# Two attention layers, one with rotary embedding, each followed by an FFN

A Trainium2 kernel in Tile, and a series of changes to it. Each change is traced through the code, then its result is given.

The kernel keeps four batches of 1024 rows in SBUF and runs an attention layer, an FFN, a latent attention layer with rotary embedding, and the FFN again. Attention walks 256 steps, each covering 128 queries of one pair of heads: TensorE writes scores to PSUM, ScalarE takes exponentials, VectorE transposes 32x32 blocks into `T`, and sixteen block DMAs complete the transpose in `pT`. `weigh` multiplies `pT` by the values for two steps at a time, the sums are multiplied by the reciprocal totals that travelled in `pT`, and `project` adds the result to `xs`. Preparation of later pairs is filed as pieces under step numbers, and that of the first pair runs as a prologue. Tile orders every reader after its writers and hands out the slots of each tag, from one to six.

## The inputs

The reference program's inputs, by name, type and shape:

~~~text
L0_attn_a_x: float32 [4, 1024, 256]
L0_attn_a_kernel: float32 [3, 16, 256, 64]
L0_attn_a_WO: float32 [1, 1024, 256]
L0_attn_b_w_down_q: float32 [128, 256]
L0_attn_b_w_down_kv: float32 [128, 256]
L0_attn_b_w_up_q: float32 [1024, 128]
L0_attn_b_w_up_k: float32 [1024, 128]
L0_attn_b_w_up_v: float32 [1024, 128]
L0_attn_b_w_out: float32 [256, 1024]
L0_attn_b_ln_scale: float32 [256]
L0_attn_b_ln_bias: float32 [256]
L0_ffn_w1: float32 [256, 1024]
L0_ffn_b1: float32 [1024]
L0_ffn_w2: float32 [1024, 256]
L0_ffn_b2: float32 [256]
~~~

## The kernel

This version passes the check below.

~~~python
from contextlib import ExitStack
import concourse.bass as bass
import concourse.tile as tile
from concourse import mybir
from concourse.bass import ts
from concourse.masks import make_identity
from concourse._compat import with_exitstack
F32 = mybir.dt.float32
AF = mybir.ActivationFunctionType
ALU = mybir.AluOpType
AX = mybir.AxisListType
PSUM = bass.MemoryType.PSUM
P = 128
B, S, D = 4, 1024, 256
H, DH = 16, 64
F = 1024
NC = D // P
NT = S // P
NF = F // P
QB = 512
NQB = S // QB
TQ = QB // P
SQ = 32
NG = P // SQ
HB = 2
NHB = NT // HB
LAG = 4
NK = 2 * NT + 1
SENT = NG * HB * NK * SQ
POOL_DMA = 5
EPS = 1e-5
@with_exitstack
def hybrid_block_kernel(
    ctx: ExitStack,
    tc: tile.TileContext,
    x, wqkv_a, wo_a, wdq, wdkv, wuq, wuk, wuv, wo_b, ln_s, ln_b, w1, b1, w2, b2,
    rope_cos, rope_sin, out,
):
    nc = tc.nc
    ctx.enter_context(tc.manual_schedule())
    const = ctx.enter_context(tc.tile_pool(name="const", bufs=1))
    small = ctx.enter_context(tc.tile_pool(name="small", bufs=6))
    ps_sc = ctx.enter_context(tc.tile_pool(name="ps_sc", bufs=3, space=PSUM))
    ps_mm = ctx.enter_context(tc.tile_pool(name="ps_mm", bufs=2, space=PSUM))
    pool = lambda name, bufs: ctx.enter_context(tc.tile_pool(name=name, bufs=bufs))
    pp, tp, ptp, otp, tmp = pool("p", 2), pool("T", 2), pool("pT", 2), pool("oT", 1), pool("tmp", 1)
    lowp, highp, xnp, rp = pool("low", 2), pool("high", 2), pool("xn", 1), pool("rope", 2)
    qkp, vp, wp, wop = pool("qk", 2), pool("v", 2), pool("wp", 2), pool("wo", 2)
    xv = x.rearrange("(b t p) d -> b p t d", p=P, t=NT)
    ov = out.rearrange("(b t p) d -> b p t d", p=P, t=NT)
    xs = [const.tile([P, NT, D], F32, tag=f"x{b}", name=f"x{b}") for b in range(B)]
    for h in range(NQB):
        nc.sync.dma_start(xs[0][:, ts(h, TQ), :], xv[0, :, ts(h, TQ), :])
    ident = const.tile([P, P], F32, name="ident")
    make_identity(nc, ident)
    eps = const.tile([P, 1], F32, name="eps")
    nc.vector.memset(eps, EPS)
    b1_sb = const.tile([P, NF], F32, name="b1_sb")
    lns_sb = const.tile([P, NC], F32, name="lns_sb")
    lnb_sb = const.tile([P, NC], F32, name="lnb_sb")
    w1_sb = const.tile([P, NC, F], F32, name="w1_sb")
    w2_sb = const.tile([P, NF, D], F32, name="w2_sb")
    b2_sb = const.tile([P, D], F32, name="b2_sb")
    wd_sb = const.tile([P, 2, NC, P], F32, name="wd_sb")
    cos_sb = const.tile([P, S], F32, name="cos_sb")
    sin_sb = const.tile([P, S], F32, name="sin_sb")
    def load_rest():
        for b in range(1, B):
            nc.sync.dma_start(xs[b], xv[b])
        nc.gpsimd.dma_start(w1_sb, w1.rearrange("(c p) f -> p c f", p=P))
        nc.gpsimd.dma_start(w2_sb, w2.rearrange("(c p) d -> p c d", p=P))
        nc.gpsimd.dma_start(b2_sb, b2.partition_broadcast(P))
        for i, w in enumerate((wdq, wdkv)):
            nc.gpsimd.dma_start(wd_sb[:, i], w.rearrange("(c p) r -> p c r", p=P))
        for j in range(2):
            nc.gpsimd.dma_start(cos_sb[j * DH : (j + 1) * DH, :], rope_cos)
            nc.gpsimd.dma_start(sin_sb[j * DH : (j + 1) * DH, :], rope_sin)
        nc.gpsimd.dma_start(b1_sb, b1.rearrange("(c p) -> p c", p=P))
        nc.gpsimd.dma_start(lns_sb, ln_s.rearrange("(c p) -> p c", p=P))
        nc.gpsimd.dma_start(lnb_sb, ln_b.rearrange("(c p) -> p c", p=P))
    def scaling(name, blocks, again=False):
        where = {}
        for b, qb in blocks:
            for t in range(TQ):
                where[b, qb * TQ + t] = len(where)
        m = len(where)
        mv = const.tile([P, m, 2], F32, name=f"{name}_mv")
        rstd = const.tile([P, m], F32, name=f"{name}_rstd")
        shift = const.tile([P, m], F32, name=f"{name}_shift")
        more = const.tile([P, m], F32, name=f"{name}_more") if again else None
        def measure(b, t):
            stats = small.tile([P, 6], F32, tag="stats", name="stats")
            nc.vector.bn_stats(stats, xs[b][:, t, :])
            nc.vector.bn_aggr(mv[:, where[b, t], :], stats)
        def finish():
            nc.scalar.activation(rstd, mv[:, :, 1], AF.Sqrt, bias=eps)
            nc.vector.reciprocal(rstd, rstd)
            if again:
                nc.vector.tensor_mul(more, mv[:, :, 1], rstd)
                nc.vector.tensor_mul(more, more, rstd)
                nc.scalar.activation(more, more, AF.Sqrt, bias=eps)
                nc.vector.reciprocal(more, more)
            nc.vector.tensor_mul(shift, mv[:, :, 0], rstd)
            nc.vector.tensor_scalar_mul(shift, shift, -1.0)
        def get(b, t):
            i = slice(where[b, t], where[b, t] + 1)
            return shift[:, i], rstd[:, i], more[:, i] if again else None
        return measure, finish, {k: (lambda k=k: get(*k)) for k in where}
    def standardize(dst, src, shift, rstd):
        nc.scalar.activation(dst, src, AF.Identity, scale=rstd, bias=shift)
    def transposed(dst, src, c, affine=None):
        tr = ps_mm.tile([P, TQ, P], F32, tag="mm", name="tr")
        for t in range(TQ):
            nc.tensor.transpose(tr[:, t, :], src[:, t, ts(c, P)], ident)
        trf = tr.rearrange("p t q -> p (t q)")
        if affine is None:
            nc.scalar.copy(dst[:, c, :], trf)
        else:
            nc.scalar.activation(
                dst[:, c, :], trf, AF.Identity,
                scale=affine[0][:, c : c + 1], bias=affine[1][:, c : c + 1],
            )
    def paired(out, parts, first=True, last=True):
        for i, (lhsT, rhs) in enumerate(parts):
            for j in range(2):
                nc.tensor.matmul(
                    out[ts(j, DH)], lhsT[:, ts(j, DH)], rhs[j],
                    start=(first and i == 0), stop=(last and i == len(parts) - 1),
                )
    def attention(prep_batch, prep_pair, wo):
        pairs = [(b, pr) for b in range(B) for pr in range(NF)]
        steps = [(g, qs) for g in range(len(pairs)) for qs in range(NT)]
        n = len(steps)
        pieces, first = {}, []
        tiles, wos = {}, {}
        def load_out(g):
            wos[g] = wop.tile([P, D], F32, tag="wo", name="wo")
            nc.gpsimd.dma_start(wos[g], wo[ts(pairs[g][1], P), :])
        for g, (b, pr) in enumerate(pairs):
            for k, f in prep_batch(b) if pr == 0 else ():
                first.append(f) if g == 0 else pieces.setdefault(NT * g - 4 * NT + k, []).append(f)
            tiles[g], load, work = prep_pair(b, pr)
            if g < 2:
                first.insert(g, load)
            else:
                pieces.setdefault(NT * g - NT - 4, []).append(load)
            pieces.setdefault(NT * g - 1, []).append(lambda g=g: load_out(g))
            for k, f in work:
                first.append(f) if g == 0 else pieces.setdefault(NT * g - NT + k, []).append(f)
        av = {}
        sc, probs, total, T, pT, oT = {}, {}, {}, {}, {}, {}
        def scores(s):
            g, qs = steps[s]
            qT, kT = tiles[g]["qT"], tiles[g]["kT"]
            for j in range(2):
                sc[s, j] = ps_sc.tile([P, S], F32, tag="sc", name="sc")
            for m in range(S // 512):
                for j in range(2):
                    rows = slice(j * DH, (j + 1) * DH)
                    nc.tensor.matmul(
                        sc[s, j][:, ts(m, 512)], qT()[rows, ts(qs, P)], kT()[rows, ts(m, 512)],
                        start=True, stop=True,
                    )
        def exponentials(s, j):
            if j == 0:
                probs[s] = pp.tile([P, NK, NG, SQ], F32, tag="p", name="p")
                total[s] = small.tile([P, 2], F32, tag="total", name="total")
            nmax = small.tile([P, 1], F32, tag="nmax", name="nmax")
            nc.vector.tensor_reduce(nmax, sc[s, j], AX.X, ALU.max, negate=True)
            nc.scalar.activation(
                probs[s][:, ts(j, NT)].rearrange("p k c i -> p (k c i)"), sc.pop((s, j)), AF.Exp,
                bias=nmax, accum_out=total[s][:, j : j + 1],
            )
        def invert(s):
            t = total.pop(s)
            nc.vector.reciprocal(t, t)
            nc.scalar.copy(
                probs[s][:, 2 * NT].rearrange("p (j c) i -> p j (c i)", j=2),
                t.unsqueeze(2).to_broadcast([P, 2, DH]),
            )
        def turn(s):
            h, q = divmod(s, HB)
            if q == 0:
                T[h] = tp.tile([P, SENT], F32, tag="T", name="T").rearrange(
                    "p (c q k i) -> p c q k i", c=NG, q=HB, k=NK
                )
            nc.vector.transpose(
                T[h][:, :, q, :, :].rearrange("p c k i -> p k c i"), probs.pop(s)
            )
        squares = [(a, c) for a in range(NG) for c in range(NG)]
        def send(h, engine, which):
            if h not in pT:
                pT[h] = ptp.tile([P, SENT], F32, tag="pT", name="pT").rearrange(
                    "p (a q k i) -> p a q k i", a=NG, q=HB, k=NK
                )
            for a, c in which:
                engine.dma_start(pT[h][ts(c, SQ), a], T[h][ts(a, SQ), c])
        def weigh(h, part):
            v = tiles[HB * h // NT]["v"]()
            if part == 0:
                av[h] = ps_mm.tile([P, HB * P], F32, tag="mm", name="av")
            half = range(part * NT // 2, (part + 1) * NT // 2)
            paired(
                av[h], [(v[:, k], [pT[h][:, :, :, j * NT + k, :] for j in range(2)]) for k in half],
                first=(part == 0), last=(part == 1),
            )
            if part == 1:
                got = tmp.tile([P, HB * P], F32, tag="sums", name="sums")
                nc.scalar.copy(got, av.pop(h))
                oT[h] = otp.tile([P, HB * P], F32, tag="oT", name="oT")
                nc.gpsimd.tensor_tensor(
                    oT[h].rearrange("p (q a i) -> p a q i", a=NG, i=SQ),
                    got.rearrange("p (a q i) -> p a q i", a=NG, i=SQ),
                    pT.pop(h)[:, :, :, 2 * NT, :],
                    op=ALU.mult,
                )
        def project(h):
            g, t0 = divmod(HB * h, NT)
            b, pr = pairs[g]
            po = ps_mm.tile([P, HB, D], F32, tag="mm", name="po")
            for t in range(HB):
                paired(po[:, t, :], [(oT[h][:, ts(t, P)], [wos[g]] * 2)])
            oT.pop(h)
            got = tmp.tile([P, HB, D], F32, tag="tmp", name="got")
            nc.scalar.copy(got, po)
            xd = xs[b][:, t0 : t0 + HB, :]
            nc.gpsimd.tensor_add(xd, xd, got)
        def steps_with(others):
            for k, f in others:
                pieces.setdefault(k, []).append(f)
            for s in range(-1, n + LAG + 1):
                h, part = divmod(s - LAG, HB)
                ahead = 0 <= s + 1 < n
                if 0 <= s < n:
                    invert(s)
                if ahead:
                    scores(s + 1)
                    exponentials(s + 1, 0)
                if part == 0 and 0 <= s // HB - 1 < n // HB:
                    send(s // HB - 1, nc.gpsimd, squares[len(squares) - POOL_DMA :])
                    T.pop(s // HB - 1)
                if part == 0 and 0 <= h - 1 < n // HB:
                    project(h - 1)
                if 0 <= h < n // HB:
                    weigh(h, part)
                if ahead:
                    exponentials(s + 1, 1)
                if 0 <= s < n:
                    turn(s)
                if part == 1 and 0 <= s < n:
                    send(s // HB, nc.sync, squares[: len(squares) - POOL_DMA])
                for f in pieces.get(s, ()):
                    f()
        return first, steps_with
    blocks = [(b, qb) for b in range(B) for qb in range(NQB)]
    class Rows:
        def __init__(self, name, sets, again=False):
            self.finish, self.get, self.by = [], {}, {}
            for i, which in enumerate(sets):
                measure, finish, get = scaling(f"{name}{i}", which, again)
                self.finish.append(finish)
                self.get.update(get)
                self.by.update({k: measure for k in get})
        def measure(self, n, t):
            b, t = blocks[n][0], blocks[n][1] * TQ + t
            self.by[b, t](b, t)
        def factors(self, n, t):
            return self.get[blocks[n][0], blocks[n][1] * TQ + t]()
    def ffn(rows, store):
        xn, hT, gT, po = {}, {}, {}, {}
        def normed(n):
            b, qb = blocks[n]
            xn[n] = xnp.tile([P, TQ, D], F32, tag="xn", name="xn")
            for t in range(TQ):
                xt = xs[b][:, qb * TQ + t, :]
                standardize(xn[n][:, t, :], xt, *rows.factors(n, t)[:2])
                nc.gpsimd.tensor_add(xt, xt, b2_sb)
        def turned(n):
            hT[n] = lowp.tile([P, NC, QB], F32, tag="low", name="hT")
            for c in range(NC):
                transposed(hT[n], xn[n], c)
        def up(n, f):
            if f == 0:
                gT[n] = tp.tile([P, SENT], F32, tag="T", name="gT")[
                    :, : NF * QB
                ].rearrange("p (f q) -> p f q", f=NF)
            ph = ps_sc.tile([P, QB], F32, tag="sc", name="ph")
            for c in range(NC):
                nc.tensor.matmul(
                    ph, w1_sb[:, c, ts(f, P)], hT[n][:, c, :],
                    start=(c == 0), stop=(c == NC - 1),
                )
            nc.scalar.activation(gT[n][:, f, :], ph, AF.Gelu, bias=b1_sb[:, f : f + 1])
        def down(n, t):
            b, qb = blocks[n]
            if t % 2 == 0:
                po[n] = ps_mm.tile([P, 2, D], F32, tag="mm", name="po")
            for f in range(NF):
                nc.tensor.matmul(
                    po[n][:, t % 2, :], gT[n][:, f, ts(t, P)], w2_sb[:, f, :],
                    start=(f == 0), stop=(f == NF - 1),
                )
            if t % 2:
                t0 = qb * TQ + t - 1
                xd = xs[b][:, t0 : t0 + 2, :]
                nc.vector.tensor_add(xd, xd, po[n])
                if store:
                    nc.sync.dma_start(ov[b, :, t0 : t0 + 2, :], xd)
        return normed, turned, up, down
    def ffn_between(rows, store, n_steps, nxt=None, prologue=(), ramp=None):
        normed, turned, up, down = ffn(rows, store)
        prologue = list(prologue)
        n = n_steps
        ends = [(n - 20 + i, lambda i=i: rows.measure(i // TQ, i % TQ)) for i in range(2 * TQ)]
        ends += [(n - 2, lambda: rows.finish[0]()), (n - 2, lambda: normed(0)), (n - 1, lambda: turned(0))]
        ends += [(n - 1 + (0, 0, 0, 1, 2, 2, 3, 3)[f], lambda f=f: up(0, f)) for f in range(NF)]
        ends += [(n, lambda: normed(1))]
        ends += [(n + 1, lambda m=m, t=t: rows.measure(m, t)) for m in range(2, 6) for t in range(TQ)]
        ends += [(n + 2, lambda: rows.finish[1]()), (n + 3, lambda: turned(1)), (n + 4, lambda: down(0, 0))]
        def rest():
            for t in range(1, TQ):
                down(0, t)
            for m in range(1, len(blocks)):
                for f in range(NF):
                    up(m, f)
                    if f == 1 and m + 1 < len(blocks):
                        normed(m + 1)
                    if f == 2 and m == 1:
                        for i in range(2 * TQ):
                            rows.measure(6 + i // TQ, i % TQ)
                    if f == 3 and nxt:
                        for t in range(TQ):
                            nxt.measure(m - 1, t) if m <= 6 else None
                    if f == 4 and m == 3:
                        rows.finish[2]()
                        if nxt:
                            nxt.finish[0]()
                    for _ in range((0, 0, 0, 0, 1, 1, 2, 2)[m]):
                        if prologue:
                            prologue.pop(0)()
                if m + 1 < len(blocks):
                    turned(m + 1)
                    for t in range(TQ):
                        down(m, t)
            while prologue:
                prologue.pop(0)()
            if nxt:
                nxt.finish[1]()
            else:
                for t in range(TQ):
                    down(len(blocks) - 1, t)
        last = [(t - 1, lambda t=t: down(len(blocks) - 1, t)) for t in range(TQ)]
        if nxt:
            last += [
                (12 + 2 * i, lambda i=i: nxt.measure(6 + i // TQ, i % TQ)) for i in range(2 * TQ)
            ] + [(30, lambda: nxt.finish[2]())]
        return ends, rest, last
    def layer_a():
        scale_a = 1.0 / (DH * DH * H)
        hTs = {}
        rows = Rows("a", (blocks[:1], blocks[1:2], blocks[2:]))
        def batch_a(b):
            work = []
            for qb in range(NQB):
                k = {}
                def straight(t, b=b, k=k, qb=qb):
                    if t == 0 and b == 0:
                        for i in range(TQ):
                            rows.measure(qb, i)
                        rows.finish[qb]()
                    if t == 0:
                        k["xn"] = xnp.tile([P, TQ, D], F32, tag="xn", name="xn")
                    standardize(
                        k["xn"][:, t, :], xs[b][:, qb * TQ + t, :],
                        *rows.factors(NQB * b + qb, t)[:2],
                    )
                def turned(c, b=b, k=k, qb=qb):
                    if c == 0:
                        p, tag = ((lowp, "low"), (highp, "high"))[qb]
                        hTs[b, qb] = p.tile([P, NC, QB], F32, tag=tag, name="hT")
                    transposed(hTs[b, qb], k["xn"], c)
                work += [(10 * qb + t, lambda t=t, f=straight: f(t)) for t in range(TQ)]
                work += [(10 * qb + 5 + 2 * c, lambda c=c, f=turned: f(c)) for c in range(NC)]
            return work
        def pair_a(b, pr):
            made = {}
            def load():
                w = made["w"] = wp.tile([P, 3, NC, P], F32, tag="w", name="w")
                for i in (1, 0, 2):
                    nc.gpsimd.dma_start(
                        w[:, i], wqkv_a[i, :, ts(pr, P)].rearrange("(c p) f -> p c f", p=P)
                    )
            def qk(i, qb):
                name = ("qT", "kT")[i]
                if qb == 0:
                    made[name] = qkp.tile([P, S], F32, tag=name, name=name)
                pq = ps_mm.tile([P, QB], F32, tag="mm", name="pq")
                paired(pq, [
                    (made["w"][:, i, c, :], [hTs[b, qb][:, c, :]] * 2) for c in range(NC)
                ])
                dst = made[name][:, ts(qb, QB)]
                if i == 0:
                    nc.scalar.mul(dst, pq, scale_a)
                else:
                    nc.scalar.copy(dst, pq)
            def values(m):
                if m == 0:
                    made["v"] = vp.tile([P, NT, P], F32, tag="v", name="v")
                pv = ps_mm.tile([P, 2, P], F32, tag="mm", name="pv")
                for t in range(2):
                    qb, tt = divmod(2 * m + t, TQ)
                    paired(pv[:, t, :], [
                        (hTs[b, qb][:, c, ts(tt, P)], [made["w"][:, 2, c, :]] * 2)
                        for c in range(NC)
                    ])
                nc.scalar.copy(made["v"][:, ts(m, 2), :], pv)
            work = [(5 - 4 * i + 2 * qb, lambda i=i, qb=qb: qk(i, qb)) for i in (1, 0) for qb in range(NQB)]
            work += [(5 + 2 * m, lambda m=m: values(m)) for m in range(NT // 2)]
            return {name: lambda name=name: made[name] for name in ("qT", "kT", "v")}, load, work
        later = [(4 + i, lambda i=i: rows.measure(2 + i // TQ, i % TQ)) for i in range(6 * TQ)]
        later += [(4 + 6 * TQ, lambda: rows.finish[2]())]
        first, steps = attention(batch_a, pair_a, wo_a)
        return first, lambda others: steps(later + others)
    def layer_b(rows):
        scale_b = 1.0 / 8.0
        cs = {}
        def batch_b(b):
            work = []
            for qb in range(NQB):
                k = {}
                def first(t, b=b, k=k, qb=qb):
                    if t == 0:
                        if b:
                            k["x1"] = xnp.tile([P, TQ, D], F32, tag="xn", name="x1")
                        else:
                            k["x1"] = ptp.tile([P, SENT], F32, tag="pT", name="x1")[
                                :, : TQ * D
                            ].rearrange("p (t d) -> p t d", t=TQ)
                    xt = xs[b][:, qb * TQ + t, :]
                    standardize(k["x1"][:, t, :], xt, *rows.factors(NQB * b + qb, t)[:2])
                    nc.gpsimd.tensor_add(xt, xt, k["x1"][:, t, :])
                def second(t, b=b, k=k, qb=qb):
                    x1 = k["x1"][:, t, :]
                    nc.scalar.mul(x1, x1, rows.factors(NQB * b + qb, t)[2])
                def turned(c, k=k):
                    if c == 0:
                        k["hT"] = lowp.tile([P, NC, QB], F32, tag="low", name="hT")
                    transposed(k["hT"], k["x1"], c, affine=(lns_sb, lnb_sb))
                def down(i, k=k, qb=qb):
                    if qb == 0:
                        cs[b, i] = highp.tile([P, NC, QB], F32, tag="high", name=f"c{i}").rearrange(
                            "p c q -> p (c q)"
                        )
                    pc = ps_mm.tile([P, QB], F32, tag="mm", name="pc")
                    paired(pc, [(wd_sb[:, i, c, :], [k["hT"][:, c, :]] * 2) for c in range(NC)])
                    nc.scalar.copy(cs[b, i][:, ts(qb, QB)], pc)
                work += [(10 * qb + t, lambda t=t, f=first: f(t)) for t in range(TQ)]
                work += [(10 * qb + t + 2, lambda t=t, f=second: f(t)) for t in range(TQ)]
                work += [(10 * qb + 7 + 2 * c, lambda c=c, f=turned: f(c)) for c in range(NC)]
                work += [(3 * NT + 1 - 2 * i, lambda i=i, f=down: f(i)) for i in range(2)]
            return work
        def pair_b(b, pr):
            made = {}
            def load():
                w = made["w"] = wp.tile([P, 3, NC, P], F32, tag="w", name="w")[:, :, 0, :]
                for i, up in enumerate((wuq, wuk, wuv)):
                    nc.gpsimd.dma_start(w[:, i], up[:, ts(pr, P)])
            def qk(i, qb):
                pq = ps_mm.tile([P, QB], F32, tag="mm", name="pq")
                paired(pq, [(made["w"][:, i, :], [cs[b, i][:, ts(qb, QB)]] * 2)])
                straight = rp.tile([P, QB], F32, tag="straight", name="straight")
                made[i, qb] = straight
                nc.scalar.mul(straight, pq, (scale_b, 1.0)[i])
            def rotate(i, qb):
                name, cols = ("qT", "kT")[i], ts(qb, QB)
                if qb == 0:
                    made[name] = qkp.tile([P, S], F32, tag=name, name=name)
                straight, dst = made[i, qb], made[name][:, cols]
                nc.gpsimd.tensor_mul(dst, straight, cos_sb[:, cols])
                nc.gpsimd.tensor_mul(straight, straight, sin_sb[:, cols])
                for r in range(2):
                    nc.gpsimd.dma_start(dst[r::2], straight[1 - r :: 2], accum_op=ALU.add)
            def values(qb):
                if qb == 0:
                    made["v"] = vp.tile([P, NT, P], F32, tag="v", name="v")
                pv = ps_mm.tile([P, TQ, P], F32, tag="mm", name="pv")
                for t in range(TQ):
                    lhsT = cs[b, 1][:, ts(qb * TQ + t, P)]
                    paired(pv[:, t, :], [(lhsT, [made["w"][:, 2, :]] * 2)])
                nc.scalar.copy(made["v"][:, ts(qb, TQ), :], pv)
            work = []
            for i in (1, 0):
                for qb in range(NQB):
                    k = 3 - 4 * i + 2 * qb
                    work += [(k, lambda i=i, qb=qb: qk(i, qb))]
                    work += [(k + 1, lambda i=i, qb=qb: rotate(i, qb))]
            work += [(5 + 2 * qb, lambda qb=qb: values(qb)) for qb in range(NQB)]
            return {name: lambda name=name: made[name] for name in ("qT", "kT", "v")}, load, work
        return attention(batch_b, pair_b, wo_b)
    n_steps = B * NF * NT
    sets = (blocks[:2], blocks[2:6], blocks[6:])
    first_a, steps_a = layer_a()
    rows_b = Rows("b", sets, again=True)
    first_b, steps_b = layer_b(rows_b)
    end_a, rest_a, ramp_b = ffn_between(Rows("f", sets), False, n_steps, rows_b, first_b)
    end_b, rest_b, _ = ffn_between(Rows("g", sets), True, n_steps)
    for f in first_a[:2]:
        f()
    load_rest()
    for f in first_a[2:]:
        f()
    steps_a(end_a)
    rest_a()
    steps_b(ramp_b + end_b)
    rest_b()
def _rope_tables():
    import numpy as np
    base = 10000.0
    inv_freq = 1.0 / base ** (np.arange(0, DH, 2, dtype=np.float32) / DH)
    freqs = np.outer(np.arange(S, dtype=np.float32), inv_freq)
    cos = np.concatenate([np.cos(freqs), np.cos(freqs)], -1)[:, ::2]
    sin = np.concatenate([np.sin(freqs), np.sin(freqs)], -1)[:, ::2]
    cos = np.repeat(cos.T, 2, axis=0)
    sin = np.repeat(sin.T, 2, axis=0)
    sin[1::2] *= -1.0
    return cos.astype(np.float32), sin.astype(np.float32)
def kernel(**inputs):
    import numpy as np
    import concourse.bacc as bacc
    from concourse.bass_utils import run_bass_kernel_spmd
    given = {k: np.asarray(v) for k, v in inputs.items()}
    a, b, f = "L0_attn_a_", "L0_attn_b_", "L0_ffn_"
    cos, sin = _rope_tables()
    laid = {
        "x": given[a + "x"].reshape(B * S, D),
        "wqkv_a": given[a + "kernel"].transpose(0, 2, 1, 3).reshape(3, D, F),
        "wo_a": given[a + "WO"][0].reshape(DH, H, D).transpose(1, 0, 2).reshape(F, D),
        "wdq": given[b + "w_down_q"].T,
        "wdkv": given[b + "w_down_kv"].T,
        "wuq": given[b + "w_up_q"].T,
        "wuk": given[b + "w_up_k"].T,
        "wuv": given[b + "w_up_v"].T,
        "wo_b": given[b + "w_out"].T,
        "ln_s": given[b + "ln_scale"],
        "ln_b": given[b + "ln_bias"],
        "w1": given[f + "w1"],
        "b1": given[f + "b1"],
        "w2": given[f + "w2"],
        "b2": given[f + "b2"],
        "rope_cos": cos,
        "rope_sin": sin,
    }
    nc = bacc.Bacc("TRN2", target_bir_lowering=False, num_devices=1)
    arrays, args = {}, []
    for name, v in laid.items():
        arrays[f"in_{name}"] = v = np.ascontiguousarray(v)
        args.append(
            nc.dram_tensor(f"in_{name}", v.shape, mybir.dt.from_np(v.dtype), kind="ExternalInput").ap()
        )
    args.append(nc.dram_tensor("out_0", (B * S, D), F32, kind="ExternalOutput").ap())
    with tile.TileContext(nc) as tc:
        hybrid_block_kernel(tc, *args)
    r = run_bass_kernel_spmd(nc, [arrays], core_ids=[0])
    return r.results[0]["out_0"].reshape(B, S, D)
~~~

## The check

Each version is built for the chip and then run in the instruction-level simulator with its race detector on. The run must end, and the outputs must be finite and agree with the reference within bounds. A version can fail by a data race (a PSUM bank conflict among them), a semaphore race, a deadlock, NaN or inf, wrong values, a read of memory that it has not written, or a refusal by the build. The simulator fills memory that was never written with NaN and refuses most reads of bytes that still belong to an earlier tile. Tile gives a tile its slot at its first write; tiles of one tag take their slots in the order in which the code first writes them, while other ready work may be reordered; a deadlock over slots is found when the kernel is built.

## Change 1, to the kernel above

~~~diff
--- before.py
+++ after.py
@@ -155,12 +155,14 @@
             for j in range(2):
                 sc[s, j] = ps_sc.tile([P, S], F32, tag="sc", name="sc")
             for m in range(S // 512):
-                for j in range(2):
-                    rows = slice(j * DH, (j + 1) * DH)
-                    nc.tensor.matmul(
-                        sc[s, j][:, ts(m, 512)], qT()[rows, ts(qs, P)], kT()[rows, ts(m, 512)],
-                        start=True, stop=True,
-                    )
+                for half in range(2):
+                    for j in range(2):
+                        rows = slice(j * DH, (j + 1) * DH)
+                        nc.tensor.matmul(
+                            sc[s, j][ts(half, DH), ts(m, 512)],
+                            qT()[rows, ts(2 * qs + half, DH)], kT()[rows, ts(m, 512)],
+                            start=True, stop=True,
+                        )
         def exponentials(s, j):
             if j == 0:
                 probs[s] = pp.tile([P, NK, NG, SQ], F32, tag="p", name="p")
@@ -187,7 +189,10 @@
             nc.vector.transpose(
                 T[h][:, :, q, :, :].rearrange("p c k i -> p k c i"), probs.pop(s)
             )
-        squares = [(a, c) for a in range(NG) for c in range(NG)]
+        squares = [
+            ((a + 2 * i) % NG, (c + 2 * (i ^ x)) % NG)
+            for x in range(2) for a in range(2) for c in range(2) for i in range(2)
+        ]
         def send(h, engine, which):
             if h not in pT:
                 pT[h] = ptp.tile([P, SENT], F32, tag="pT", name="pT").rearrange(
@@ -204,16 +209,14 @@
                 av[h], [(v[:, k], [pT[h][:, :, :, j * NT + k, :] for j in range(2)]) for k in half],
                 first=(part == 0), last=(part == 1),
             )
-            if part == 1:
-                got = tmp.tile([P, HB * P], F32, tag="sums", name="sums")
-                nc.scalar.copy(got, av.pop(h))
-                oT[h] = otp.tile([P, HB * P], F32, tag="oT", name="oT")
-                nc.gpsimd.tensor_tensor(
-                    oT[h].rearrange("p (q a i) -> p a q i", a=NG, i=SQ),
-                    got.rearrange("p (a q i) -> p a q i", a=NG, i=SQ),
-                    pT.pop(h)[:, :, :, 2 * NT, :],
-                    op=ALU.mult,
-                )
+        def divide(h):
+            oT[h] = otp.tile([P, HB * P], F32, tag="oT", name="oT")
+            nc.vector.tensor_tensor(
+                oT[h].rearrange("p (q a i) -> p a q i", a=NG, i=SQ),
+                av.pop(h).rearrange("p (a q i) -> p a q i", a=NG, i=SQ),
+                pT.pop(h)[:, :, :, 2 * NT, :],
+                op=ALU.mult,
+            )
         def project(h):
             g, t0 = divmod(HB * h, NT)
             b, pr = pairs[g]
@@ -245,6 +248,8 @@
                     weigh(h, part)
                 if ahead:
                     exponentials(s + 1, 1)
+                if part == 1 and 0 <= h < n // HB:
+                    divide(h)
                 if 0 <= s < n:
                     turn(s)
                 if part == 1 and 0 <= s < n:
@@ -522,7 +527,7 @@
     sin = np.concatenate([np.sin(freqs), np.sin(freqs)], -1)[:, ::2]
     cos = np.repeat(cos.T, 2, axis=0)
     sin = np.repeat(sin.T, 2, axis=0)
-    sin[1::2] *= -1.0
+    sin[0::2] *= -1.0
     return cos.astype(np.float32), sin.astype(np.float32)
 def kernel(**inputs):
     import numpy as np
~~~

The change splits each `scores` matmul into two 64-row halves, reorders `squares`, moves the normalizing multiply into a VectorE `divide` that reads `av` from PSUM, and negates the even instead of the odd rows of the sine table. Two things are to be checked: whether `divide` reads a finished `av[h]` and `pT[h]`, and whether the negated `sin` rows match the rows `rotate` multiplies before its exchange.

`h, part = divmod(s - LAG, HB)` puts `weigh(h, 0)` at `s = 2h + 4` and `weigh(h, 1)`, which closes the accumulation, at `s = 2h + 5`; `divide(h)` follows in that iteration. The blocks of `pT[h]` were sent at `2h + 1` (eleven) and `2h + 2` (five), and Tile makes readers wait for them. The reordered `squares` names 16 distinct pairs, and the score halves fill rows 0-63 and 64-127. The Trainium skill's PSUM page allows VectorE one PSUM tensor input; `av` is the only one. `divide` reads finished operands.

`rotate` does `nc.gpsimd.tensor_mul(straight, straight, sin_sb[:, cols])` and then adds `straight[1 - r :: 2]` into `dst[r::2]`. Each row therefore carries the sine of its source row: even rows receive `sin` of the odd row, odd rows that of the even row.

With `sin[0::2] *= -1.0`, even rows become q_even·cos + q_odd·sin and odd rows q_odd·cos − q_even·sin. Queries and keys both turn by the negative angle, so scores depend on the reversed position difference, and layer B's output is wrong.

Verdict: it gives wrong values.

Result: the version gave wrong values.

~~~text
output 0 (4, 1024, 256): relative error 1.140e+00 (under 2e-2 is asked for); farthest at (1, 829, 217): -177.77874755859375 for 74.74625396728516
~~~

## Change 2, to the kernel above

~~~diff
--- before.py
+++ after.py
@@ -190,9 +190,7 @@
         squares = [(a, c) for a in range(NG) for c in range(NG)]
         def send(h, engine, which):
             if h not in pT:
-                pT[h] = ptp.tile([P, SENT], F32, tag="pT", name="pT").rearrange(
-                    "p (a q k i) -> p a q k i", a=NG, q=HB, k=NK
-                )
+                pT[h] = ptp.tile([P, NG, HB, NK, SQ], F32, tag="pT", name="pT")
             for a, c in which:
                 engine.dma_start(pT[h][ts(c, SQ), a], T[h][ts(a, SQ), c])
         def weigh(h, part):
~~~

The change allocates `pT[h]` in `send` directly as a five-dimensional tile instead of rearranging a flat tile of `SENT` columns. Two things are to be checked: whether the dimension order `NG, HB, NK, SQ` gives `send`, `weigh` and the final multiply the addresses they had, and whether the flat `x1` tile of tag `pT` still fits the slots it shares with the new shape.

In the tile `[P, NG, HB, NK, SQ]` the strides per partition are 2·17·32 = 1088 for `a`, 544 for `q`, 32 for `k` and 1 for `i`. Splitting a flat row by `"p (a q k i) -> p a q k i"` gives the same four strides. `pT[h][ts(c, SQ), a]` in `send` is 1088 contiguous elements from `a`·1088, `weigh` takes 4·2·32 = 256 columns for key tile `j * NT + k`, the width of `av[h]`, and the multiply takes index `2 * NT` = 16, the last of 17. Every address is kept.

The new tile holds 4·2·17·32 = 4352 floats per partition, which is `SENT`, so it and `x1` ask for slots of equal size; `x1` uses the first `TQ * D` = 1024.

The tag has two slots. The two `x1` tiles are last read by `transposed` in the prologue, before layer B's first `send`. From there `pT[h + 2]` is first written at the end of iteration `2h + 5`, after `weigh(h, 1)` there has popped `pT[h]`.

Verdict: it passes the check.

Result: the version passed the check.

## Change 3, to the kernel above

~~~diff
--- before.py
+++ after.py
@@ -146,7 +146,7 @@
                 pieces.setdefault(NT * g - NT - 4, []).append(load)
             pieces.setdefault(NT * g - 1, []).append(lambda g=g: load_out(g))
             for k, f in work:
-                first.append(f) if g == 0 else pieces.setdefault(NT * g - NT + k, []).append(f)
+                first.append(f) if g == 0 else pieces.setdefault(max(NT * g - NT + k, -1), []).append(f)
         av = {}
         sc, probs, total, T, pT, oT = {}, {}, {}, {}, {}, {}
         def scores(s):
@@ -187,7 +187,10 @@
             nc.vector.transpose(
                 T[h][:, :, q, :, :].rearrange("p c k i -> p k c i"), probs.pop(s)
             )
-        squares = [(a, c) for a in range(NG) for c in range(NG)]
+        squares = [
+            ((a + 2 * i) % NG, (c + 2 * (i ^ x)) % NG)
+            for x in range(2) for a in range(2) for c in range(2) for i in range(2)
+        ]
         def send(h, engine, which):
             if h not in pT:
                 pT[h] = ptp.tile([P, SENT], F32, tag="pT", name="pT").rearrange(
@@ -462,24 +465,29 @@
         def pair_b(b, pr):
             made = {}
             def load():
-                w = made["w"] = wp.tile([P, 3, NC, P], F32, tag="w", name="w")[:, :, 0, :]
+                made["w"] = wp.tile([P, 3, NC, P], F32, tag="w", name="w")
                 for i, up in enumerate((wuq, wuk, wuv)):
-                    nc.gpsimd.dma_start(w[:, i], up[:, ts(pr, P)])
-            def qk(i, qb):
+                    nc.gpsimd.dma_start(made["w"][:, i, 0, :], up[:, ts(pr, P)])
+            def change_over():
+                w = made["w"][:, :2].rearrange("p i c (f r) -> p i c f r", r=2)
+                for r in range(2):
+                    nc.gpsimd.tensor_copy(w[:, :, 1, :, r], w[:, :, 0, :, 1 - r])
+            def qk(i, qb, turned):
                 pq = ps_mm.tile([P, QB], F32, tag="mm", name="pq")
-                paired(pq, [(made["w"][:, i, :], [cs[b, i][:, ts(qb, QB)]] * 2)])
-                straight = rp.tile([P, QB], F32, tag="straight", name="straight")
-                made[i, qb] = straight
-                nc.scalar.mul(straight, pq, (scale_b, 1.0)[i])
+                paired(pq, [(made["w"][:, i, turned, :], [cs[b, i][:, ts(qb, QB)]] * 2)])
+                name = ("qT", "kT")[i]
+                if turned:
+                    dst = made[i, qb] = rp.tile([P, QB], F32, tag="turned", name="turned")
+                else:
+                    if qb == 0:
+                        made[name] = qkp.tile([P, S], F32, tag=name, name=name)
+                    dst = made[name][:, ts(qb, QB)]
+                nc.scalar.mul(dst, pq, (scale_b, 1.0)[i])
             def rotate(i, qb):
-                name, cols = ("qT", "kT")[i], ts(qb, QB)
-                if qb == 0:
-                    made[name] = qkp.tile([P, S], F32, tag=name, name=name)
-                straight, dst = made[i, qb], made[name][:, cols]
-                nc.gpsimd.tensor_mul(dst, straight, cos_sb[:, cols])
-                nc.gpsimd.tensor_mul(straight, straight, sin_sb[:, cols])
-                for r in range(2):
-                    nc.gpsimd.dma_start(dst[r::2], straight[1 - r :: 2], accum_op=ALU.add)
+                dst, turned = made[("qT", "kT")[i]][:, ts(qb, QB)], made[i, qb]
+                nc.gpsimd.tensor_mul(dst, dst, cos_sb[:, ts(qb, QB)])
+                nc.gpsimd.tensor_mul(turned, turned, sin_sb[:, ts(qb, QB)])
+                nc.gpsimd.tensor_add(dst, dst, turned)
             def values(qb):
                 if qb == 0:
                     made["v"] = vp.tile([P, NT, P], F32, tag="v", name="v")
@@ -492,8 +500,8 @@
             for i in (1, 0):
                 for qb in range(NQB):
                     k = 3 - 4 * i + 2 * qb
-                    work += [(k, lambda i=i, qb=qb: qk(i, qb))]
-                    work += [(k + 1, lambda i=i, qb=qb: rotate(i, qb))]
+                    work += [(k + m, lambda i=i, qb=qb, m=m: qk(i, qb, m)) for m in range(2)]
+                    work += [(k + 2, lambda i=i, qb=qb: rotate(i, qb))]
             work += [(5 + 2 * qb, lambda qb=qb: values(qb)) for qb in range(NQB)]
             return {name: lambda name=name: made[name] for name in ("qT", "kT", "v")}, load, work
         return attention(batch_b, pair_b, wo_b)
@@ -522,7 +530,7 @@
     sin = np.concatenate([np.sin(freqs), np.sin(freqs)], -1)[:, ::2]
     cos = np.repeat(cos.T, 2, axis=0)
     sin = np.repeat(sin.T, 2, axis=0)
-    sin[1::2] *= -1.0
+    sin[0::2] *= -1.0
     return cos.astype(np.float32), sin.astype(np.float32)
 def kernel(**inputs):
     import numpy as np
~~~

The change computes the pair-exchanged projections from a second weight plane instead of an accumulating DMA, defines `change_over` to fill that plane, clamps work keys, reorders `squares` and moves the sine negation. Two things are to be checked: whether plane 1 of `made["w"]` is written before `qk` reads it, and whether `made["w"][:, 2, :]` in `values` has the shape its matmul into `pv` needs.

`load` fills `made["w"][:, i, 0, :]`, plane 0, and `change_over` is what copies into plane 1. The list starts as `work = []` and receives `qk`, `rotate` and `values` entries, so `change_over` is not among the pieces, while `qk(i, qb, 1)` multiplies by `made["w"][:, i, 1, :]`. That is a fault of contents: the operand's shape is right, so tracing goes past it, and it could show only when instructions run.

`made["w"]` is now the whole tile `[P, 3, NC, P]`; the kernel's `load` stored it cut by `[:, :, 0, :]`. In `values`, `made["w"][:, 2, :]` therefore leaves `[P, NC, P]`, with 2·128 = 256 free elements. `paired` hands this as `rhs[j]` to a matmul whose output is a 64-row half of `pv[:, t, :]`, 128 columns wide.

Pair 0's `values(0)` comes after 2 loads, 24 batch pieces, 8 `qk` and 4 `rotate` in the prologue, which `rest` pops while tracing. The matmul with 256 columns for 128 stops the build there, before anything executes.

Verdict: the build refuses it.

Result: the version was refused by the build.

~~~text
AssertionError: matmul output free dimension mismatch: expected 256 (rhs free dimension), but got 128
  line 343, in rest: prologue.pop(0)()
  line 505, in <lambda>: work += [(5 + 2 * qb, lambda qb=qb: values(qb)) for qb in range(NQB)]
  line 497, in values: paired(pv[:, t, :], [(lhsT, [made["w"][:, 2, :]] * 2)])
  line 126, in paired: nc.tensor.matmul(
~~~

## Change 4, to the kernel above

~~~diff
--- before.py
+++ after.py
@@ -146,7 +146,7 @@
                 pieces.setdefault(NT * g - NT - 4, []).append(load)
             pieces.setdefault(NT * g - 1, []).append(lambda g=g: load_out(g))
             for k, f in work:
-                first.append(f) if g == 0 else pieces.setdefault(NT * g - NT + k, []).append(f)
+                first.append(f) if g == 0 else pieces.setdefault(max(NT * g - NT + k, -1), []).append(f)
         av = {}
         sc, probs, total, T, pT, oT = {}, {}, {}, {}, {}, {}
         def scores(s):
@@ -187,7 +187,10 @@
             nc.vector.transpose(
                 T[h][:, :, q, :, :].rearrange("p c k i -> p k c i"), probs.pop(s)
             )
-        squares = [(a, c) for a in range(NG) for c in range(NG)]
+        squares = [
+            ((a + 2 * i) % NG, (c + 2 * (i ^ x)) % NG)
+            for x in range(2) for a in range(2) for c in range(2) for i in range(2)
+        ]
         def send(h, engine, which):
             if h not in pT:
                 pT[h] = ptp.tile([P, SENT], F32, tag="pT", name="pT").rearrange(
@@ -462,38 +465,43 @@
         def pair_b(b, pr):
             made = {}
             def load():
-                w = made["w"] = wp.tile([P, 3, NC, P], F32, tag="w", name="w")[:, :, 0, :]
+                made["w"] = wp.tile([P, 3, NC, P], F32, tag="w", name="w")
                 for i, up in enumerate((wuq, wuk, wuv)):
-                    nc.gpsimd.dma_start(w[:, i], up[:, ts(pr, P)])
-            def qk(i, qb):
+                    nc.gpsimd.dma_start(made["w"][:, i, 0, :], up[:, ts(pr, P)])
+            def change_over():
+                w = made["w"][:, :2].rearrange("p i c (f r) -> p i c f r", r=2)
+                for r in range(2):
+                    nc.gpsimd.tensor_copy(w[:, :, 1, :, r], w[:, :, 0, :, 1 - r])
+            def qk(i, qb, turned):
                 pq = ps_mm.tile([P, QB], F32, tag="mm", name="pq")
-                paired(pq, [(made["w"][:, i, :], [cs[b, i][:, ts(qb, QB)]] * 2)])
-                straight = rp.tile([P, QB], F32, tag="straight", name="straight")
-                made[i, qb] = straight
-                nc.scalar.mul(straight, pq, (scale_b, 1.0)[i])
+                paired(pq, [(made["w"][:, i, turned, :], [cs[b, i][:, ts(qb, QB)]] * 2)])
+                name = ("qT", "kT")[i]
+                if turned:
+                    dst = made[i, qb] = rp.tile([P, QB], F32, tag="turned", name="turned")
+                else:
+                    if qb == 0:
+                        made[name] = qkp.tile([P, S], F32, tag=name, name=name)
+                    dst = made[name][:, ts(qb, QB)]
+                nc.scalar.mul(dst, pq, (scale_b, 1.0)[i])
             def rotate(i, qb):
-                name, cols = ("qT", "kT")[i], ts(qb, QB)
-                if qb == 0:
-                    made[name] = qkp.tile([P, S], F32, tag=name, name=name)
-                straight, dst = made[i, qb], made[name][:, cols]
-                nc.gpsimd.tensor_mul(dst, straight, cos_sb[:, cols])
-                nc.gpsimd.tensor_mul(straight, straight, sin_sb[:, cols])
-                for r in range(2):
-                    nc.gpsimd.dma_start(dst[r::2], straight[1 - r :: 2], accum_op=ALU.add)
+                dst, turned = made[("qT", "kT")[i]][:, ts(qb, QB)], made[i, qb]
+                nc.gpsimd.tensor_mul(dst, dst, cos_sb[:, ts(qb, QB)])
+                nc.gpsimd.tensor_mul(turned, turned, sin_sb[:, ts(qb, QB)])
+                nc.gpsimd.tensor_add(dst, dst, turned)
             def values(qb):
                 if qb == 0:
                     made["v"] = vp.tile([P, NT, P], F32, tag="v", name="v")
                 pv = ps_mm.tile([P, TQ, P], F32, tag="mm", name="pv")
                 for t in range(TQ):
                     lhsT = cs[b, 1][:, ts(qb * TQ + t, P)]
-                    paired(pv[:, t, :], [(lhsT, [made["w"][:, 2, :]] * 2)])
+                    paired(pv[:, t, :], [(lhsT, [made["w"][:, 2, 0, :]] * 2)])
                 nc.scalar.copy(made["v"][:, ts(qb, TQ), :], pv)
-            work = []
+            work = [(-2, change_over)]
             for i in (1, 0):
                 for qb in range(NQB):
                     k = 3 - 4 * i + 2 * qb
-                    work += [(k, lambda i=i, qb=qb: qk(i, qb))]
-                    work += [(k + 1, lambda i=i, qb=qb: rotate(i, qb))]
+                    work += [(k + m, lambda i=i, qb=qb, m=m: qk(i, qb, m)) for m in range(2)]
+                    work += [(k + 2, lambda i=i, qb=qb: rotate(i, qb))]
             work += [(5 + 2 * qb, lambda qb=qb: values(qb)) for qb in range(NQB)]
             return {name: lambda name=name: made[name] for name in ("qT", "kT", "v")}, load, work
         return attention(batch_b, pair_b, wo_b)
@@ -522,7 +530,7 @@
     sin = np.concatenate([np.sin(freqs), np.sin(freqs)], -1)[:, ::2]
     cos = np.repeat(cos.T, 2, axis=0)
     sin = np.repeat(sin.T, 2, axis=0)
-    sin[1::2] *= -1.0
+    sin[0::2] *= -1.0
     return cos.astype(np.float32), sin.astype(np.float32)
 def kernel(**inputs):
     import numpy as np
~~~

The change replaces the accumulating rotation DMA by matmuls with column-exchanged weights that `change_over` prepares, clamps work keys at -1, reorders `squares` and negates the even sine rows. Two things are to be checked: whether `change_over` runs after `load` and before `qk` for every pair, the second included, and whether the negated `sin` rows fit a product taken after the exchange.

For pair 0, `first` holds `load` at index 0 and `change_over` ahead of every `qk`. Pair 1's `load` is also in `first`; its `change_over` gets key max(8 − 8 − 2, −1) = −1, where `steps_with` begins, and the first reader of plane 1, `qk(1, 0, 1)`, has key 0. For `g >= 2` the keys are 8g − 12 for `load`, 8g − 10 for `change_over` and 8g − 8 for that reader. So each plane is written before it is read.

The last `rotate(0, 1)` has key 8g − 1, after `scores(8g)` in that iteration, but those scores read query columns 0-127, which `rotate(0, 0)` finished at 8g − 3. `kT` of pair `g`, now first written by `qk(1, 0, 0)` at 8g − 9, comes after the last scores of pair `g − 2` at 8g − 10, so its two slots hold. `made["w"][:, 2, 0, :]` has the 128 columns of `pv[:, t, :]`.

`change_over` copies column 2f + 1 − r to 2f + r, so an even row of `turned` holds q_odd and is multiplied by its own, negated sine. Even rows give q_even·cos − q_odd·sin, odd rows q_odd·cos + q_even·sin: the kernel's rotation. `squares` still names 16 distinct pairs.

Verdict: it passes the check.

Result: the version passed the check.

## Change 5, to the kernel above

~~~diff
--- before.py
+++ after.py
@@ -335,9 +335,8 @@
                         rows.finish[2]()
                         if nxt:
                             nxt.finish[0]()
-                    for _ in range((0, 0, 0, 0, 1, 1, 2, 2)[m]):
-                        if prologue:
-                            prologue.pop(0)()
+                    if m >= 4 and prologue:
+                        prologue.pop(0)()
                 if m + 1 < len(blocks):
                     turned(m + 1)
                     for t in range(TQ):
~~~

The change makes `rest` run one `prologue` piece per `up` for blocks from the fourth index on, instead of one and later two. Two things are to be checked: whether the pieces left over still run before `steps_b` needs their tiles, and whether the prologue's `hT`, now alive at another place among the `turned` calls, leaves tag `low` a slot for each first write.

`first_b` has 36 pieces: 2 loads, 24 batch pieces and 10 of pair 0's `work`. Blocks `m` = 4 to 7 now pop 8 each, 32 in all. The four left are `qk(0, 1)`, `rotate(0, 1)`, `values(0)` and `values(1)`, and `while prologue:` runs them inside `rest`. `steps_b` is called after `rest_a()`, so `qT`, `kT` and `v` are complete before its scores. The factors for the first pieces come from `nxt.finish[0]()` at `m == 3`, ahead of them.

Tag `low` has two slots. With pieces counted from 0, the first prologue `hT` is written by pieces 10 and 11 and last read by 12 and 13, all in block 5, beside `hT[5]`; it is done when `turned(6)` writes `hT[6]`.

The second is written by pieces 22 and 23, after `up(6, 6)` and `up(6, 7)`, beside `hT[6]`. `turned(7)` comes next; `up(6, 7)`, the last reader of `hT[6]`, is already issued, so `hT[7]` takes that slot while pieces 24 and 25 finish with the prologue's tile.

Verdict: it passes the check.

Result: the version passed the check.

## Change 6, to the kernel above

~~~diff
--- before.py
+++ after.py
@@ -155,12 +155,14 @@
             for j in range(2):
                 sc[s, j] = ps_sc.tile([P, S], F32, tag="sc", name="sc")
             for m in range(S // 512):
-                for j in range(2):
-                    rows = slice(j * DH, (j + 1) * DH)
-                    nc.tensor.matmul(
-                        sc[s, j][:, ts(m, 512)], qT()[rows, ts(qs, P)], kT()[rows, ts(m, 512)],
-                        start=True, stop=True,
-                    )
+                for half in range(2):
+                    for j in range(2):
+                        rows = slice(j * DH, (j + 1) * DH)
+                        nc.tensor.matmul(
+                            sc[s, j][ts(half, DH), ts(m, 512)],
+                            qT()[rows, ts(2 * qs + half, DH)], kT()[rows, ts(m, 512)],
+                            start=True, stop=True,
+                        )
         def exponentials(s, j):
             if j == 0:
                 probs[s] = pp.tile([P, NK, NG, SQ], F32, tag="p", name="p")
@@ -187,7 +189,10 @@
             nc.vector.transpose(
                 T[h][:, :, q, :, :].rearrange("p c k i -> p k c i"), probs.pop(s)
             )
-        squares = [(a, c) for a in range(NG) for c in range(NG)]
+        squares = [
+            ((a + 2 * i) % NG, (c + 2 * (i ^ x)) % NG)
+            for x in range(2) for a in range(2) for c in range(2) for i in range(2)
+        ]
         def send(h, engine, which):
             if h not in pT:
                 pT[h] = ptp.tile([P, SENT], F32, tag="pT", name="pT").rearrange(
@@ -204,16 +209,14 @@
                 av[h], [(v[:, k], [pT[h][:, :, :, j * NT + k, :] for j in range(2)]) for k in half],
                 first=(part == 0), last=(part == 1),
             )
-            if part == 1:
-                got = tmp.tile([P, HB * P], F32, tag="sums", name="sums")
-                nc.scalar.copy(got, av.pop(h))
-                oT[h] = otp.tile([P, HB * P], F32, tag="oT", name="oT")
-                nc.gpsimd.tensor_tensor(
-                    oT[h].rearrange("p (q a i) -> p a q i", a=NG, i=SQ),
-                    got.rearrange("p (a q i) -> p a q i", a=NG, i=SQ),
-                    pT.pop(h)[:, :, :, 2 * NT, :],
-                    op=ALU.mult,
-                )
+        def divide(h):
+            oT[h] = otp.tile([P, HB * P], F32, tag="oT", name="oT")
+            nc.vector.tensor_tensor(
+                oT[h].rearrange("p (q a i) -> p a q i", a=NG, i=SQ),
+                av.pop(h).rearrange("p (a q i) -> p a q i", a=NG, i=SQ),
+                pT.pop(h)[:, :, :, 2 * NT, :],
+                op=ALU.mult,
+            )
         def project(h):
             g, t0 = divmod(HB * h, NT)
             b, pr = pairs[g]
@@ -245,6 +248,8 @@
                     weigh(h, part)
                 if ahead:
                     exponentials(s + 1, 1)
+                if part == 1 and 0 <= h < n // HB:
+                    divide(h)
                 if 0 <= s < n:
                     turn(s)
                 if part == 1 and 0 <= s < n:
@@ -468,18 +473,20 @@
             def qk(i, qb):
                 pq = ps_mm.tile([P, QB], F32, tag="mm", name="pq")
                 paired(pq, [(made["w"][:, i, :], [cs[b, i][:, ts(qb, QB)]] * 2)])
-                straight = rp.tile([P, QB], F32, tag="straight", name="straight")
-                made[i, qb] = straight
-                nc.scalar.mul(straight, pq, (scale_b, 1.0)[i])
-            def rotate(i, qb):
-                name, cols = ("qT", "kT")[i], ts(qb, QB)
+                name = ("qT", "kT")[i]
                 if qb == 0:
                     made[name] = qkp.tile([P, S], F32, tag=name, name=name)
-                straight, dst = made[i, qb], made[name][:, cols]
-                nc.gpsimd.tensor_mul(dst, straight, cos_sb[:, cols])
-                nc.gpsimd.tensor_mul(straight, straight, sin_sb[:, cols])
+                straight = made[name][:, ts(qb, QB)]
+                turned = rp.tile([P, QB], F32, tag="turned", name="turned")
+                made[i, qb] = straight, turned
+                nc.scalar.mul(straight, pq, (scale_b, 1.0)[i])
                 for r in range(2):
-                    nc.gpsimd.dma_start(dst[r::2], straight[1 - r :: 2], accum_op=ALU.add)
+                    nc.gpsimd.dma_start(turned[r::2], straight[1 - r :: 2])
+            def rotate(i, qb):
+                straight, turned = made[i, qb]
+                nc.gpsimd.tensor_mul(straight, straight, cos_sb[:, ts(qb, QB)])
+                nc.gpsimd.tensor_mul(turned, turned, sin_sb[:, ts(qb, QB)])
+                nc.gpsimd.tensor_add(straight, straight, turned)
             def values(qb):
                 if qb == 0:
                     made["v"] = vp.tile([P, NT, P], F32, tag="v", name="v")
@@ -522,7 +529,7 @@
     sin = np.concatenate([np.sin(freqs), np.sin(freqs)], -1)[:, ::2]
     cos = np.repeat(cos.T, 2, axis=0)
     sin = np.repeat(sin.T, 2, axis=0)
-    sin[1::2] *= -1.0
+    sin[0::2] *= -1.0
     return cos.astype(np.float32), sin.astype(np.float32)
 def kernel(**inputs):
     import numpy as np
~~~

The change halves the `scores` matmuls, reorders `squares`, adds a VectorE `divide` reading PSUM, and exchanges rotation rows by plain DMAs into `turned` before the sine product, negating even sine rows. Two things are to be checked: whether the DMAs into `turned` read `straight` before `rotate` scales it in place and agree with the new sign, and whether `divide` meets a finished `av[h]` and `pT[h]`.

In `qk`, ScalarE writes `straight`, and two DMAs fill `turned[r::2]` from `straight[1 - r :: 2]`, 64 rows each and all 128 together. `rotate` is filed one key later, and in pair 0's list right behind its `qk`. Its in-place cosine product overwrites rows those DMAs read, so Tile holds it until they finish; the sine product waits for their writes. An even row of `turned` is q_odd and meets the negated even sine row, giving q_even·cos − q_odd·sin; odd rows give q_odd·cos + q_even·sin, as in the kernel. `kT` of pair `g` is now first written at 8g − 9, after the last scores of pair `g − 2` at 8g − 10, so two slots hold.

`divide(h)` follows `weigh(h, 1)` at `2h + 5`, which closes the accumulation; `pT[h]` was sent at `2h + 1` and `2h + 2`. Only `av` is in PSUM, and the Trainium skill's PSUM page allows VectorE one such tensor input. The halved scores cover rows 0-63 and 64-127, and `squares` has 16 distinct pairs.

Verdict: it passes the check.

Result: the version passed the check.

## Change 7, on top of change 4

~~~diff
--- before.py
+++ after.py
@@ -146,7 +146,7 @@
                 pieces.setdefault(NT * g - NT - 4, []).append(load)
             pieces.setdefault(NT * g - 1, []).append(lambda g=g: load_out(g))
             for k, f in work:
-                first.append(f) if g == 0 else pieces.setdefault(max(NT * g - NT + k, -1), []).append(f)
+                first.append(f) if g == 0 else pieces.setdefault(NT * g - NT + k, []).append(f)
         av = {}
         sc, probs, total, T, pT, oT = {}, {}, {}, {}, {}, {}
         def scores(s):
~~~

The change removes the lower bound of -1 from the step keys under which `attention` files each pair's `work` in `pieces`. Two things are to be checked: whether every key in `pieces`, that of `change_over` for the second pair included, lies in the range `steps_with` walks, and whether plane 1 of each pair's `made["w"]` is written before `qk` multiplies by it.

`pair_b` opens its list with `work = [(-2, change_over)]`, and `attention` files it under `NT * g - NT + k`. For `g` = 1 that is 8 − 8 − 2 = −2. `steps_with` walks `for s in range(-1, n + LAG + 1)` and fetches `pieces.get(s, ())`, so key −2 is never fetched. Pair 0's `change_over` sits in `first`, and pairs from 2 on have keys 8g − 10, from 6 upward. Pair 1 alone loses its copy.

Pair 1's `load` runs from `first` and writes `made["w"][:, i, 0, :]`, plane 0. `qk(1, 0, 0)` at key −1 reads that plane. `qk(1, 0, 1)` at key 0 reads `made["w"][:, 1, 1, :]`, plane 1 of the key weights.

Tag `w` has two slots, and layer A's `load` filled them with `w[:, i]` over both `NC` planes. In pair 1's slot the plane-1 bytes therefore still belong to a layer A tile, and the simulator refuses the matmul's read. A chip would multiply by those old weights and rotate the keys wrongly.

Verdict: it reads memory that it has not written, or goes out of bounds.

Result: the version read memory that it had not written, or went out of bounds.

~~~text
RuntimeError: Attempt to read data for sbuf tensor w_13700 (id: 1993) accessed memory that's potentially conflicting with
  - w_12184 (line 391, id: 1797)
~~~
